# A change to a kernel

A Trainium2 kernel in Tile. Each change is traced through the code before it is run; then its result is given, and at the end why.

## The inputs

From the reference program:

~~~python
kernel_name = 'mk_decoder_preln_d1_seqx_r4_49a13c'
~~~

The reference program's inputs, by name, type and shape:

~~~text
x: float32 [16, 256, 256]
ctx_1024: float32 [16, 256, 256]
mask_1x1xSxS2_ik0: int32 [1, 1, 256, 256]
L0_attn_Wq: float32 [256, 256]
L0_attn_Wk: float32 [256, 256]
L0_attn_Wv: float32 [256, 256]
L0_attn_Wb: float32 [256, 4]
L0_attn_wq_conv: float32 [256, 4]
L0_attn_wk_conv: float32 [256, 4]
L0_attn_wv_conv: float32 [256, 4]
L0_attn_fir_long: float32 [4, 64, 64]
L0_attn_fir_short: float32 [4, 64, 5]
L0_attn_Wg1: float32 [272, 256]
L0_attn_bg1: float32 [256]
L0_attn_Wg2: float32 [256, 4]
L0_attn_bg2: float32 [4]
L0_attn_logit_temp: float32 [1]
L0_attn_conv_res_logit: float32 [4]
L0_attn_Wres: float32 [256, 4]
L0_attn_bres: float32 [4]
L0_attn_Wog1: float32 [264, 128]
L0_attn_bog1: float32 [128]
L0_attn_Wog2: float32 [128, 1]
L0_attn_bog2: float32 [1]
L0_attn_norm_w: float32 [64]
L0_attn_Wo: float32 [256, 256]
L0_xattn_Wq: float32 [256, 256]
L0_xattn_Wk: float32 [256, 256]
L0_xattn_Wv: float32 [256, 256]
L0_xattn_Wo: float32 [256, 256]
L0_ffn_clip_x: float32 [1]
L0_ffn_clip_down: float32 [1]
L0_ffn_w_gate: float32 [704, 256]
L0_ffn_w_up: float32 [704, 256]
L0_ffn_w_down: float32 [256, 704]
~~~

## The kernel

This version passes the check below. Parts that the changes do not touch are left out, as marked.

~~~python
from contextlib import ExitStack
import numpy as np
import concourse.bass as bass
import concourse.tile as tile
from concourse import bass_isa, mybir
from concourse._compat import with_exitstack
F32 = mybir.dt.float32
BF16 = mybir.dt.bfloat16
I32 = mybir.dt.int32
AF = mybir.ActivationFunctionType
ALU = mybir.AluOpType
AX = mybir.AxisListType
DRAM = bass.MemoryType.DRAM
P = 128
B, L, D = 16, 256, 256
NT = B * L // P
NG = 4
NGR = NT // NG
H, DH = 4, 64
NU = NG * H
XH, XD = 16, 16
KL, KS = 64, 5
IFF = 704
NI = 6
FULL = IFF // P
GSTAT = 16
QC = 128
CHG = 8
MAGIC = 12582912.0
RSQRT0 = float(0x5F3759DF)
QMAX = 127.0
# ... lines 32 to 38 stand in the diff
STAT_SCALES = (0.5 / H, 1.0 / D, 1.0 / H, 1.0 / D)
C_ID, C_UP, C_SEL, C_ST, C_YM, C_EYE, N_CONST = 0, 128, 256, 320, 321, 353, 609
def const_matrices():
    p, f = np.arange(P)[:, None], np.arange(P)[None, :]
    sel = np.concatenate([2 * c + p // DH == f[:, :32] for c in range(2)], axis=1)
    stat = np.array(STAT_SCALES)[p % 4]
    ymask = (p % 32 >= 16) & (f[:, :32] < 16)
# ... lines 46 to 100 stand in the diff
    def __getattr__(self, name):
        def op(*args, **kw):
            aps = [x for x in args if hasattr(x, "tensor")]
            out = kw["out"] if "out" in kw else aps.pop(0)
            ins = aps + [x for k, x in kw.items() if hasattr(x, "tensor") and k not in ("out", "accum_out")]
            outs = [out] + [kw[k] for k in ("accum_out",) if k in kw]
            kind, n, m = self._kind, int(np.prod(out.shape[1:])), out.shape[0]
            if kind == "dve":
# ... lines 109 to 122 stand in the diff
                    pointers = len(ins) - 1
                    rate = 0.27 if narrow and out.dtype == BF16 else 0.55 if pointers < 2 else 1.05
# ... lines 125 to 131 stand in the diff
                ns = 100.0 + n * (0.85 if out.dtype == F32 else 3.5)
# ... lines 133 to 140 stand in the diff
BANK, BANK16 = "bank", "bank16"
class Need:
    def __init__(self, *what):
        self.what = what
class Line:
    def __init__(self, rank, quota, stages):
        self.rank, self.quota, self.stages = rank, quota, list(stages)
        self.ops, self.want, self.value, self.held = [], None, None, 0
class Weave:
# ... lines 150 to 157 stand in the diff
        self.lines.append(Line(rank, quota, stages))
    def grant(self, line):
# ... lines 160 to 165 left out
        left, need = len(idle) - 1, []
# ... lines 167 to 170 left out
        for short, held in sorted(need):
# ... lines 172 to 178 left out
        dtype = F32 if line.want is BANK else BF16
# ... lines 180 to 182 left out
        self.owner[i], self.last[i], self.place[name] = line, name, i
        line.held += 1
        line.value = tile_
        return True
    def tile(self, line, pool, shape, tag, dtype, bufs):
        past = self.tiles.setdefault((id(pool), tag), [])
        n = bufs or self.bufs[id(pool)]
        old = past[-n] if len(past) >= n else None
        for x in self.lines if old else ():
            for ops in x.ops:
                if not isinstance(ops, str) and any(old in op.ins + op.outs for op in ops):
                    assert x is line, tag
                    return None
        t = pool.tile(shape, dtype, tag=tag, name=tag, bufs=bufs)
        past.append(t[:].tensor.name)
        self.clock.inherit(past[-1], old)
        return t
# ... lines 200 to 228 left out
    def ready(self, line):
        engs, wrote, read = set(), set(), set()
        for i, ops in enumerate(line.ops):
# ... lines 232 to 234 left out
            ins = {x for op in ops for x in op.ins}
# ... lines 236 to 240 left out
    def run(self, *until):
        while not (until and self.done.issuperset(until)):
            n = len(self.done)
            for line in sorted(self.lines, key=lambda x: x.rank):
                self.advance(line)
            self.lines = [x for x in self.lines if x.stages or x.ops]
            if not self.lines:
                break
            best = None
            for line in self.lines:
                for i in self.ready(line):
                    op = line.ops[i][0]
                    t = self.clock.start(op) + SWITCH * self.clock.switches(op)
                    key = t // GRAIN, line.rank, i
                    if best is None or key < best[0]:
                        best = key, line, i
            if best is not None:
                self.emit(*best[1:])
# ... lines 259 to 268 stand in the diff
    te, ve, se, ge, dq = (
        Engine(e, k)
        for e, k in ((nc.tensor, "pe"), (nc.vector, "dve"), (nc.scalar, "act"), (nc.gpsimd, "pool"), (nc.sync, "dma"))
    )
    def mm(o, lhsT, rhs, start=True, stop=True):
        return te.matmul(o, lhsT=lhsT, rhs=rhs, start=start, stop=stop)
    psum = ctx.enter_context(tc.tile_pool(name="psum", bufs=1, space=bass.MemoryType.PSUM))
    weave = Weave(Clock(), psum, tc.keep_in_program_order)
    def rows(name, n):
        return bass.AP(a[name].tensor, 0, [[0, P], [1, n]])
    def need(pool, shape, tag, dtype=F32, bufs=None):
        return Need(pool, shape, tag, dtype, bufs)
    def new(*args, **kw):
        return weave.tile(None, *need(*args, **kw).what)
    def pool(stack, name, bufs=1, **kw):
        p = stack.enter_context(tc.tile_pool(name=name, bufs=bufs, **kw))
        weave.bufs[id(p)] = bufs
        return p
    cpool = pool(ctx, "const")
    dpool = pool(ctx, "dram", space=DRAM)
# ... lines 289 to 291 left out
    upper = cm[:, C_UP : C_UP + P]
    sel = cm[:, C_SEL : C_SEL + 64].rearrange("p (c o) -> p c o", c=2)
    stat = cm[:, C_ST : C_ST + 1]
    ymask = cm[:, C_YM : C_YM + 32]
# ... lines 296 to 301 stand in the diff
    nc.vector.memset(magic, MAGIC)
    def wide(ap, n):
        return ap.unsqueeze(2).to_broadcast([ap.shape[0], ap.shape[1], n])
    def every(ap, n):
        return ap.unsqueeze(1).to_broadcast([ap.shape[0], n, ap.shape[1]])
    def heads_of(ap):
        return ap.rearrange("p n (h d) -> p (n h) d", d=DH)
# ... lines 309 to 314 left out
        for _ in range(3):
# ... lines 316 to 319 left out
    def layernorm(pool, dst, src, tag):
        n = src.shape[1]
        mv = yield need(pool, [P, n, 2], tag + "mv")
        st = yield need(pool, [P, n, 6], tag + "st")
        for i in range(n):
            yield ve.bn_stats(st[:, i, :], src[:, i, :])
        for i in range(n):
            yield ve.bn_aggr(mv[:, i, :], st[:, i, :])
        r = yield need(pool, [P, n], tag + "r")
        yield ge.tensor_scalar(r, mv[:, :, 1], EPS, None, ALU.add)
        yield ge.tensor_tensor(r, r, mhalf[:, :n], ALU.pow)
        for i in range(n):
            yield ve.tensor_scalar(
                dst[:, i, :], src[:, i, :], mv[:, i, 0:1], r[:, i : i + 1], ALU.subtract, ALU.mult
            )
# ... lines 335 to 343 left out
    x_t = a["x"].rearrange("b (s p) d -> p (b s) d", p=P)
    out_t = out.rearrange("b (s p) d -> p (b s) d", p=P)
    v_d = new(dpool, [NT, P, D], "v_d")
    long_d = new(dpool, [NT, P, D], "long_d")
    short_d = new(dpool, [NT, P, D], "short_d")
    hT_d = [new(dpool, [P, 2, NG * P], f"hT_d{g}") for g in range(NGR)]
    dlt_d = [new(dpool, [P, NG, D], f"dlt_d{g}") for g in range(NGR)]
# ... lines 351 to 355 left out
    wp, a1, sm = pool(s1, "w1"), pool(s1, "a1"), pool(s1, "sm", 2)
    sv, s0 = ExitStack(), ExitStack()
    vp, a0, w5 = pool(sv, "vw"), pool(s0, "a0"), pool(s0, "w5", 2)
# ... lines 359 to 372 left out
    wbr = new(wp, [P, 2, 32], "wbr")
# ... lines 374 to 403 left out
        for w, src in loads:
# ... lines 405 to 410 left out
        yield se.activation(rsp, rsp, AF.Exp, scale=-1.0)
        yield se.activation(static, static, AF.Exp, scale=-1.0)
# ... lines 413 to 421 left out
        ps = (yield BANK16)[:, : 2 * L].rearrange("p (k q) -> p k q", k=2)
# ... lines 423 to 427 left out
    def project(name, hT, dst):
        w, cw = proj[name]
        for m in range(2):
            ps = yield BANK
            for k in range(2):
                yield mm(ps, w[:, k, m * P : (m + 1) * P], hT[:, k, :], k == 0, k == 1)
            src = ps.rearrange("p (b t) -> p b t", b=2)
            acc = dst[m]
            yield se.activation(acc, src, AF.Copy, scale=cw[:, m, 3:4])
            for d in range(1, 4):
                op = ve.scalar_tensor_tensor(
                    acc[:, :, d:], src[:, :, : L - d], cw[:, m, 3 - d : 4 - d], acc[:, :, d:], ALU.mult, ALU.add
                )
                yield op.frees(ps) if d == 3 else op
    vws = [new(vp, [P, 2, NT, QC], f"vw{q}", bufs=1) for q in range(2)]
    vTs = []
    for lane in range(2):
        vTs.append(new(a0, [P, 2, 2, DH + L], f"vT{lane}"))
        nc.gpsimd.memset(vTs[-1][:, :, :, :DH], 0.0)
    def stage_a0(g):
        tl = slice(NG * g, NG * (g + 1))
# ... lines 449 to 455 stand in the diff
        vT = vTs[g % 2]
        yield from project("v", hT, [vT[:, m, :, DH:] for m in range(2)])
        for m in range(2):
            yield se.activation(vT[:, m, :, DH:], vT[:, m, :, DH:], AF.Silu)
# ... lines 460 to 508 left out
    zero = new(a0, [P, NU * 32], "zero", bufs=1)
    nc.gpsimd.memset(zero, 0.0)
    u_d = new(dpool, [NU, P, 32], "u_d")
# ... lines 512 to 517 stand in the diff
        tl = slice(NG * g, NG * (g + 1))
        hT = (yield wide_tile("me")).rearrange("p (c t) -> p c t", c=2)
# ... lines 520 to 538 stand in the diff
        pn = bank[:, : NG * 96].rearrange("p (s o) -> p s o", s=NG)
        yield [te.transpose(pn[:, t, :], nz[:, t * P : (t + 1) * P], ident[:96, :96]) for t in range(NG)]
        e1 = yield need(sm, [P, NG, 2 * H], "e1")
        yield se.activation(e1, pn[:, :, 64 : 64 + 2 * H], AF.Tanh, scale=0.5)
# ... lines 543 to 568 left out
        kkT = kT
        for c in range(2):
            ps = yield BANK
            yield [
                te.transpose(ps[:, t * P : (t + 1) * P], kks[t % 2][:, t // 2, c * P : (c + 1) * P], ident)
                for t in range(NG)
# ... lines 575 to 589 stand in the diff
    def delta_2(g, st):
        at = yield need(a1, [P, 3 * 256], "blocks")
        ar, x16, up = (at[:, i * 256 : i * 256 + 256].rearrange("p (r i) -> p r i", i=16) for i in range(3))
# ... lines 593 to 595 left out
        for j in range(15):
            n = 15 - j
            shape = [P, j + 1, n]
# ... lines 599 to 610 left out
    def delta_3(g, st):
        tl = slice(NG * g, NG * (g + 1))
        qT, kkT, ng, y3 = st["qT"], st["kkT"], st["ng"], st["y3"]
        vv = yield need(a1, [P, NG, D], "vv")
        yield dq.dma_start(vv, v_d[tl].rearrange("n p d -> p n d"))
        ma = (yield wide_tile("ma")).rearrange("p (j u f) -> p j u f", j=2, f=32)
        u32, t32 = ma[:, 0], ma[:, 1]
        yield dq.dma_start(u32, u_d.rearrange("u p f -> p u f"))
# ... lines 619 to 633 stand in the diff
        qss = [slice(32 * q, 32 * q + 32) for q in range(4)]
        ps = (yield BANK).rearrange("p (u f) -> p u f", u=NU)
        for u in range(NU):
            yield [mm(ps[qs, u, :], ng[qs, u, qs], t32[qs, u, :]) for qs in qss]
        yield ve.tensor_tensor(y4, ps, every(ymask, NU), ALU.mult).frees(ps)
        ps = (yield BANK).rearrange("p (u f) -> p u f", u=NU)
# ... lines 640 to 642 left out
        ps = (yield BANK).rearrange("p (u f) -> p u f", u=NU)
# ... lines 644 to 650 left out
        ps = (yield BANK).rearrange("p (u f) -> p u f", u=NU)
        for u in range(NU):
            yield [mm(ps[qa, u, :], u64[qb, u, 32:], y5[qb, u, :]) for qa, qb in (qss[:2], qss[2:])]
        yield ve.transpose(u64[qss[0], :, 32:], ps[qss[0]])
        yield ve.transpose(u64[qss[2], :, 32:], ps[qss[2]]).frees(ps)
        st.update(vv=vv, at=at)
# ... lines 657 to 663 stand in the diff
        mem_r, mem_s = ma[:, : 8 * DH], mb[:, 8 * DH : 12 * DH]
# ... lines 665 to 671 stand in the diff
                return (h % 2) * 8 + (2 * b + s) * 2 + h // 2
            def tok(b):
                return slice((2 * b + s) * P, (2 * b + s + 1) * P)
            if s == 0:
                r = vv.rearrange("p (b s) (h d) -> p b s h d", b=2, d=DH)[:, :, 0]
# ... lines 677 to 689 stand in the diff
            yield se.copy(y, ps).frees(ps)
            ps = (yield BANK).rearrange("p (j d) -> p j d", j=8)
            for b, h, j, *_ in chains:
# ... lines 693 to 698 left out
            if s == 0:
# ... lines 700 to 706 left out
                yield ve.tensor_tensor(
                    dlt[:, :, 0], ps, rq4[:, :, 0, :].unsqueeze(3).to_broadcast([P, 2, H, DH]), ALU.mult
                ).frees(ps)
# ... lines 710 to 728 stand in the diff
    sgu = new(cpool, [P, 2, NI], "sgu")
# ... lines 730 to 734 left out
        yield ve.tensor_reduce(sc, raw, AX.X, ALU.max, apply_absolute_value=True)
# ... lines 736 to 776 left out
    first, second = [], []
# ... lines 778 to 786 left out
    ns = D // CHG
# ... lines 788 to 797 left out
    m1, m2 = pool(s2, "m1"), pool(s2, "m2", 2)
# ... lines 799 to 811 stand in the diff
        def kind(k):
            return q[:, :, k, :]
# ... lines 814 to 820 stand in the diff
        yield ge.tensor_tensor(t, t, t, ALU.mult)
        yield ve.scalar_tensor_tensor(kind(1), by(t), 16.0, by(sqs), ALU.mult, ALU.add)
        yield ge.tensor_tensor(by(t), kind(0), kind(0), ALU.mult)
        yield ve.scalar_tensor_tensor(by(sqs), by(t), 16.0, kind(1), ALU.mult, ALU.add)
        yield ve.tensor_scalar(t, sqs, 1e-30, None, ALU.add)
        rs = yield from rsqrt(m1, t, tag + "rs")
# ... lines 827 to 853 stand in the diff
            mc = slice(m * P, (m + 1) * P)
            for k in range(2):
                yield mm(ps, wg1[:, k, mc], hT[:, k, :], k == 0, False)
# ... lines 857 to 859 left out
        ps = bank[:, : NG * 4].rearrange("p (n k) -> p n k", n=NG)
# ... lines 861 to 863 left out
        pr = yield need(m2, [P, NG, 4], "pr")
# ... lines 865 to 874 left out
        yield ve.tensor_reduce(red, pr, AX.X, ALU.add)
        yield ve.reciprocal(red, red)
        yield ve.tensor_tensor(pr, pr, wide(red, 4), ALU.mult)
# ... lines 878 to 901 stand in the diff
            yield mm(ps[:, i : i + 1], ogT[:, i * P : (i + 1) * P], wog2)
        og = yield need(m2, [P, NG], "og")
        yield se.activation(og, ps[:, :NG], AF.Exp, bias=nbog2, scale=-1.0).frees(ps)
# ... lines 905 to 910 left out
        yield ve.tensor_scalar(f, f, 1.0 / DH, EPS, ALU.mult, ALU.add)
        rf = yield from rsqrt(m2, f, "rf")
        yield ve.tensor_tensor(f3, rf.rearrange("p (n h) -> p n h", h=H), wide(og, H), ALU.mult)
# ... lines 914 to 930 stand in the diff
    w4, c2, c3 = pool(s2, "w4"), pool(s2, "c2", 2), pool(s2, "c3", 6)
    HH = XH // 2
    stacks = []
# ... lines 934 to 945 left out
    def cross_1(b, st):
        xr = st["xr"]
# ... lines 948 to 951 left out
        ps = (yield BANK).rearrange("p (c t) -> p c t", c=2)
# ... lines 953 to 956 left out
        for side, (name, src, scale) in enumerate((("q", h2T, -0.25), ("k", cT, 1.0))):
            ps = (yield BANK).rearrange("p (m t) -> p m t", m=2)
# ... lines 959 to 981 stand in the diff
            for s in range(2):
                for k in range(2):
                    yield mm(ps[:, s, :], cT[:, k, s * P : (s + 1) * P], wx["v"][:, k, :], k == 0, k == 1)
# ... lines 985 to 988 left out
    def cross_2(b, m, st):
        qs, ks = stacks[(2 * b + m) % 3]
        mn = yield need(c2, [P, 2, HH], "mn", bufs=6)
        for h in range(HH):
            ps = (yield BANK).rearrange("p (i k) -> p i k", i=2)
            yield [mm(ps[:, i, :], qs[:KPARTS, h, i * P : (i + 1) * P], ks[:KPARTS, h, :]) for i in range(2)]
            for i in range(2):
                junk = yield need(c2, [P, L], "junkm", BF16, bufs=1)
# ... lines 997 to 1008 left out
        ps = yield BANK16
# ... lines 1010 to 1068 left out
    def cross_4(b, st):
        att, xr = st["att"], st["xr"]
        ps = (yield BANK).rearrange("p (c t) -> p c t", c=2)
# ... lines 1072 to 1075 left out
        ps = (yield BANK).rearrange("p (s d) -> p s d", s=2)
# ... lines 1077 to 1079 left out
        x2 = yield need(c2, [P, 2, D], "x2", bufs=1)
        yield ve.tensor_tensor(x2, ps, xr, ALU.add).frees(ps)
        tb = slice((b % 2) * 2, (b % 2) * 2 + 2)
        yield dq.dma_start(x2_d[b // 2][:, tb, :], x2)
        xn = yield need(c2, [P, 2, D], "att", bufs=1)
        yield from layernorm(c2, xn, x2, "ln3")
# ... lines 1086 to 1095 stand in the diff
        lines[1].append((f"x1{b}", (f"c{b // 2}",) + (f"z{2 * b - 3}",) * (b > 1), cross_1(b, st)))
        for m in range(2):
            u = 2 * b + m
            lines[2].append((f"z{u}", (f"x1{b}",) + (f"x3{u - 3}",) * (u > 2), cross_1b(b, m, st)))
            lines[3].append((f"x2{u}", (f"z{u}",), cross_2(b, m, st)))
# ... lines 1101 to 1107 stand in the diff
    s1.close()
    fpool, e2 = pool(ctx, "ffn"), pool(ctx, "e2", 2)
# ... lines 1110 to 1113 left out
    TB = NG * P
# ... lines 1115 to 1119 left out
        yield se.activation(cl, cl, AF.Exp, scale=-1.0)
# ... lines 1121 to 1136 left out
        yield se.activation(src, src, AF.Identity, bias=magic[: src.shape[0], :], scale=r)
# ... lines 1138 to 1148 left out
        ps = (yield BANK16).rearrange("p (c t) -> p c t", c=2)
# ... lines 1150 to 1152 left out
    def ffn_h(t):
        tok = slice(t * TB, (t + 1) * TB)
        for i in range(NI):
# ... lines 1156 to 1167 left out
            if j % 9 < 5:
                us = yield need(e2, [P, TB], "us", bufs=3)
# ... lines 1170 to 1176 left out
    def ffn_mid(sx):
        yield dq.dma_start(wdT[:, :FULL, :], wdT_d[:, :FULL, :])
        n = IFF - FULL * P
# ... lines 1180 to 1193 stand in the diff
            for s in range(2):
                i = 2 * i2 + s
                for k in range(NI):
                    n = min(P, IFF - k * P)
                    yield mm(ps[:, s, :], hq[:n, k, i * P : (i + 1) * P], wdT[:n, k, :], k == 0, k == NI - 1)
            yy = y[:, 2 * i2 : 2 * i2 + 2, :]
            yield ve.tensor_tensor(yy, ps, every(sd, 2), ALU.mult).frees(ps)
            yield ge.tensor_tensor(yy, yy, x2[:, 2 * i2 : 2 * i2 + 2, :], ALU.add)
        yield dq.dma_start(out_t[:, 4 * t : 4 * t + 4, :], y)
# ... lines 1203 to 1209 stand in the diff
    "L0_attn_Wq", "L0_attn_Wk", "L0_attn_Wv", "L0_attn_Wb", "L0_attn_wq_conv", "L0_attn_wk_conv",
    "L0_attn_wv_conv", "L0_attn_Wg1", "L0_attn_bg1", "L0_attn_Wg2", "L0_attn_bg2",
# ... lines 1212 to 1215 left out
def toeplitz(long, short):
    lag = 127 + np.arange(64)[None, :] - np.arange(P)[:, None]
    tz = []
    for taps in (long, short):
# ... lines 1220 to 1222 left out
        tz.append(padded[:, lag])
    tz = np.concatenate(tz, axis=2).reshape(D // QC, 2, QC // CHG, CHG // 2, P, P)
    return np.ascontiguousarray(tz.transpose(0, 2, 4, 1, 3, 5)).reshape(D // CHG, P, 2, CHG // 2, P)
# ... lines 1226 to 1233 stand in the diff
    arrays["consts"] = const_matrices()
    return arrays
def kernel(**inputs):
# ... lines 1237 to 1239 left out
    arrays = laid_out(inputs)
# ... lines 1241 to 1248 left out
~~~

## The check

Each version is built for the chip and then run in the instruction-level simulator with its race detector on. The run must end, and the outputs must be finite and agree with the reference within bounds. A version can fail by a data race, a semaphore race, a deadlock, NaN or inf, wrong values, a read of memory that it has not written, or a refusal by the build. The simulator fills memory that was never written with NaN and refuses most reads of bytes that still belong to an earlier tile. Tile gives a tile its slot at its first write; tiles of one tag take their slots in the order in which the code first writes them, while other ready work may be reordered; a deadlock over slots is found when the kernel is built.

## Change 1, to the kernel above

~~~diff
--- before.py
+++ after.py
@@ -32,7 +32,7 @@
 EPS = 1e-5
 MASKED = 3.0e38
 UW = P * P + P
-PARTS = ((0, 0), (0, 1), (1, 0), (1, 1), (0, 2), (2, 0))
+PARTS = ((0, 0), (1, 0), (2, 0), (0, 1), (1, 1), (0, 2))
 KPARTS = len(PARTS) * XD
 KMAX = KPARTS + 3
 STAT_ROWS = (0, 1, 3, 2)
@@ -46,55 +46,103 @@
     eye = np.broadcast_to(np.eye(16).reshape(1, 256), (P, 256))
     return np.concatenate([p == f, p <= f, sel, stat, ymask, eye], axis=1).astype(np.float32)
 class Op:
-    def __init__(self, emit, eng, ns, outs, ins, tail=0.0, table=None):
-        self.emit, self.eng, self.ns, self.tail, self.table = emit, eng, ns, tail, table
+    def __init__(self, emit, eng, ns, outs, ins, table=None):
+        self.emit, self.eng, self.ns, self.table = emit, eng, ns, table
         self.outs = [x.tensor.name for x in outs]
         self.ins = [x.tensor.name for x in ins]
-        self.freed = ()
+        self.freed = self.cells = ()
     def frees(self, *banks):
         self.freed = [x.tensor.name for x in banks]
         return self
+def lag(by, eng):
+    if by == "dma":
+        return 0.0
+    if by == "pool":
+        return 70.0
+    return 200.0 if by == "pe" or eng == "pe" else 145.0
 class Clock:
     def __init__(self):
-        self.free = dict.fromkeys(("pe", "dve", "act", "pool", "dma"), 0.0)
+        self.free = dict.fromkeys(("pe", "dve", "act", "pool", "dma", "bus"), 0.0)
         self.wrote, self.read, self.table, self.busy = {}, {}, None, {}
+        self.recent = []
+        self.cells = [0.0] * 16
     def start(self, op):
         t = self.free[op.eng]
         for xs, same in ((op.ins, op.eng == "pe"), (op.outs, True)):
             for x in xs:
                 end, by = self.wrote.get(x, (0.0, ""))
                 if by != op.eng or not same:
-                    t = max(t, end + (200.0 if by == "pe" else 130.0))
+                    t = max(t, end + lag(by, op.eng))
         for x in op.outs:
             for by, end in self.read.get(x, {}).items():
                 if by != op.eng:
-                    t = max(t, end + 100.0)
+                    t = max(t, end + lag(by, op.eng))
+        for i in op.cells:
+            t = max(t, self.cells[i])
         return t
     def switches(self, op):
         return op.table is not None and op.table != self.table
     def commit(self, op, keep):
         start = self.start(op)
+        if op.eng == "pe":
+            self.warm(start, keep)
+            start = self.start(op)
         end = start + op.ns
+        if op.eng == "dma":
+            end = start + 450.0
+            self.free["bus"] = max(self.free["bus"], end + 650.0) + op.ns
         if op.eng == "pe":
+            self.recent.append((start, op.cols))
             tick = start // HAM_NS
             if self.busy.get(tick - 1, 0.0) < HAM_COLS:
                 end += op.ns
+            for i in op.cells:
+                self.cells[i] = end
             self.busy[tick] = self.busy.get(tick, 0.0) + op.cols
         if self.switches(op):
             self.table = op.table
             end += 1300.0
-        self.free[op.eng] = end
-        end += op.tail
+        self.free[op.eng] = end if op.eng != "pe" else min(end, start + 27.0)
+        if op.eng == "dma":
+            end = self.free["bus"] + 900.0
         for x in op.outs:
             self.wrote[x] = end, op.eng
             self.read.pop(x, None)
         for x in op.ins:
             self.read.setdefault(x, {})[op.eng] = end
         keep(op.emit())
+    def warm(self, until, keep):
+        t = max(self.free["pe"], *self.cells)
+        while True:
+            self.recent = [x for x in self.recent if x[0] > t - HAM_NS]
+            tick = t // HAM_NS
+            cold = self.busy.get(tick - 1, 0.0) < HAM_COLS
+            ns = FILL_N * 0.42 * (1 + cold)
+            if t + ns + FILL_MARGIN > until:
+                break
+            if sum(x[1] for x in self.recent) >= FILL_COLS:
+                t = min(t + 200.0, until)
+                continue
+            keep(self.fill())
+            self.recent.append((t, FILL_N))
+            self.busy[tick] = self.busy.get(tick, 0.0) + FILL_N
+            t += ns
+            self.free["pe"] = t
+            self.cells = [t] * 16
     def inherit(self, new, old):
         if old is not None:
             self.read[new] = {"": max([*self.read.get(old, {}).values(), self.wrote.get(old, (0.0,))[0]], default=0.0)}
 TABLES = {AF.Exp: "exp", AF.Silu: "silu", AF.Gelu: "gelu", AF.Tanh: "silu"}
+def squares(ap):
+    first = ap.offset // ap.ap[0][0] % P
+    return range(first // 32, (first + ap.shape[0] - 1) // 32 + 1)
+def run(ap):
+    n = 2 if ap.dtype == BF16 else 4
+    for step, size in reversed(ap.ap):
+        if step * (2 if ap.dtype == BF16 else 4) != n:
+            break
+        n *= size
+    return n
 class Engine:
     def __init__(self, eng, kind):
         self._eng, self._kind = eng, kind
@@ -109,14 +157,15 @@
                 n = max(n, int(np.prod(ins[0].shape[1:])))
             psum = any(x.tensor.name.startswith("bank") for x in ins)
             narrow = ins and ins[0].dtype == BF16
-            tail, table, cols = 0.0, None, 0.0
+            table, cols = None, 0.0
             if kind == "dma":
-                ns, tail = n * m * (2 if out.dtype == BF16 else 4) / 330.0, 2000.0
+                ns = n * m * (2 if out.dtype == BF16 else 4) / 360.0
+                if min(run(out), run(ins[0])) < 512:
+                    ns *= 2.0
             elif kind == "pe":
                 passes = 1 if narrow else 2 if name == "transpose" else 4
                 cols = passes * n * ins[0].shape[0] / P
-                ns = 0.42 * passes * (n / 4 if m <= 32 else max(n, m) / 2 if m <= 64 else max(n, m))
-                ns = max(ns, 27.0)
+                ns = 0.4167 * passes * max(n, m) + 2.5 * min(passes, 2)
             elif kind == "dve":
                 rate = {"tensor_tensor_reduce": 1.07, "reciprocal": 6.3}.get(name, 1.05)
                 if name in ("tensor_scalar", "tensor_copy") and not psum:
@@ -125,7 +174,7 @@
                 ns = 65.0 + n * rate + 60.0 * (name == "scalar_tensor_tensor" and len(ins) > 2)
             elif kind == "act":
                 ptrs = sum(hasattr(kw.get(k), "tensor") for k in ("bias", "scale"))
-                ns = (50.0 if psum else 95.0) + 94.0 * ptrs + n * (1.5 if "accum_out" in kw else 0.83)
+                ns = (50.0 if psum else 95.0) + 94.0 * ptrs + n * (1.2 if "accum_out" in kw else 0.83)
                 if name == "activation":
                     table = TABLES.get(args[2])
             elif name == "tensor_scalar":
@@ -133,8 +182,10 @@
             else:
                 ns = 100.0 + n * (165.0 if args[-1] is ALU.pow else 2.05)
             f = getattr(self._eng, name)
-            op = Op(lambda: f(*args, **kw), kind, ns, outs, ins, tail, table)
+            op = Op(lambda: f(*args, **kw), kind, ns, outs, ins, table)
             op.cols = cols
+            if kind == "pe":
+                op.cells = [4 * i + j for i in squares(ins[0]) for j in squares(out)]
             return op
         return op
 HAM_NS, HAM_COLS = 3413.0, 3060.0
@@ -150,8 +201,8 @@
     def __init__(self, clock, psum, keep):
         self.clock, self.psum, self.keep = clock, psum, keep
         self.lines, self.done = [], set()
-        self.owner = dict.fromkeys(range(8))
-        self.last = dict.fromkeys(range(8))
+        self.owner = dict.fromkeys(range(7))
+        self.last = dict.fromkeys(range(7))
         self.place = {}
         self.tiles, self.bufs = {}, {}
     def add(self, rank, quota, *stages):
@@ -259,10 +310,17 @@
             else:
                 assert len(self.done) > n, "no line can go on"
 WINDOW = 12
+FILL_N = 128
+FILL_COLS = 5000.0
+FILL_MARGIN = 100.0
 SWITCH = 600.0
-A0_RANK, D1_RANK, D3_RANK, F_RANK = 1, 3, 2, 0
-RANKS = 1, 3, 2, 4, 6, 5
-GRAIN = 60.0
+A0_RANK = 1
+D1_RANK = 3
+D3_RANK = 2
+F_RANK = 0
+RANKS = 1, 3, 2, 4, 6, 5, 1
+QUOTAS = 2, 2, 1, 3, 4, 2, 1
+GRAIN = 20.0
 @with_exitstack
 def decoder_kernel(ctx: ExitStack, tc: tile.TileContext, a: dict, out: bass.AP):
     nc = tc.nc
@@ -296,6 +354,10 @@
     eye16 = cm[:, C_EYE : C_EYE + 256]
     ident16 = new(cpool, [P, P], "ident16", BF16)
     nc.vector.tensor_copy(ident16, ident)
+    fill = psum.tile([P, 512], F32, tag="fill", name="fill")
+    def filler():
+        return nc.tensor.matmul(fill[:, :FILL_N], lhsT=ident16, rhs=ident16, start=True, stop=True)
+    weave.clock.fill = filler
     mhalf = new(cpool, [P, NG], "mhalf")
     nc.vector.memset(mhalf, -0.5)
     magic = new(cpool, [P, 1], "magic")
@@ -449,7 +511,7 @@
         lane = str(g % 2)
         xt = yield need(a0, [P, NG, D], "xt" + lane)
         yield dq.dma_start(xt, x_t[:, tl, :])
-        yield from layernorm(sm, xt, xt, "ln1" + lane)
+        yield from layernorm(a0, xt, xt, "ln1" + lane)
         hT = yield need(a0, [P, 2, NG * P], "hT0" + lane)
         yield from to_channels(hT, xt, NG)
         yield dq.dma_start(hT_d[g], hT)
@@ -512,6 +574,7 @@
     nc.sync.dma_start(u_d.rearrange("u p f -> p u f"), zero.rearrange("p (u f) -> p u f", u=NU))
     u64 = new(a1, [P, NU, 64], "u64")
     nc.gpsimd.memset(u64, 0.0)
+    halves = slice(0, DH), slice(DH, P)
     def wide_tile(tag):
         return need(a1, [P, 2 * NG * P], tag)
     def delta_1(g, st):
@@ -520,19 +583,21 @@
         yield dq.dma_start(hT, hT_d[g])
         kT = yield need(a1, [P, 2, NG * P], "kT", bufs=2)
         qT = yield need(a1, [P, 2, NG * P], "qT", bufs=2)
-        yield from project("k", hT, [kT[:, m, :].rearrange("p (b t) -> p b t", b=2) for m in range(2)])
-        yield se.activation(kT, kT, AF.Silu)
-        yield from project("q", hT, [qT[:, m, :].rearrange("p (b t) -> p b t", b=2) for m in range(2)])
-        yield se.activation(qT, qT, AF.Silu)
+        for name, t_ in (("k", kT), ("q", qT)):
+            yield from project(name, hT, [t_[:, m, :].rearrange("p (b t) -> p b t", b=2) for m in range(2)])
+            yield se.activation(t_, t_, AF.Silu)
         ng = yield need(a1, [P, NU, P], "ng", bufs=2)
         sq = ng.rearrange("p u t -> p (u t)").rearrange("p (j c t) -> p j c t", j=2, c=2)
-        ps = yield BANK
-        for k in range(2):
-            yield mm(ps[2 * 32 : 3 * 32, :], wbr[:, k, :], hT[:, k, :], k == 0, k == 1)
         for j, t_ in enumerate((kT, qT)):
             yield se.activation(sq[:, j], t_, AF.Square)
-            for c in range(2):
-                yield mm(ps[32 * j : 32 * j + 32, :], sel[:, c, :], sq[:, j, c, :], c == 0, c == 1)
+        ps = yield BANK
+        for c in range(2):
+            yield [
+                mm(ps[32 * j : 32 * j + 32, :], lhsT, rhs, c == 0, c == 1)
+                for j, (lhsT, rhs) in enumerate(
+                    ((sel[:, c, :], sq[:, 0, c, :]), (sel[:, c, :], sq[:, 1, c, :]), (wbr[:, c, :], hT[:, c, :]))
+                )
+            ]
         nz = (yield need(a1, [P, 3 * 256], "blocks"))[:96, : NG * P]
         yield se.activation(nz, ps[:96, :], AF.Identity, bias=nbias).frees(ps)
         bank = yield BANK
@@ -575,15 +640,17 @@
             ]
             yield se.copy(kkT[:, c, :], ps).frees(ps)
         for i in range(2):
+            pss = [(yield BANK), (yield BANK)]
+            for s in range(2):
+                for c in range(2):
+                    kc = kkT[:, c, (2 * i + s) * P : (2 * i + s + 1) * P]
+                    yield [
+                        mm(pss[par][:, (2 * s + c) * P : (2 * s + c + 1) * P], kc[pr], kc[pr])
+                        for par, pr in enumerate(halves)
+                    ]
             for par in range(2):
-                pr = slice(par * DH, (par + 1) * DH)
                 us = slice(par * 8 + i * 4, par * 8 + i * 4 + 4)
-                ps = (yield BANK).rearrange("p (u t) -> p u t", u=4)
-                for s in range(2):
-                    for c in range(2):
-                        kc = kkT[pr, c, (2 * i + s) * P : (2 * i + s + 1) * P]
-                        yield mm(ps[:, 2 * s + c, :], kc, kc)
-                yield se.mul(ng[:, us, :], ps, -1.0).frees(ps)
+                yield se.mul(ng[:, us, :], pss[par].rearrange("p (u t) -> p u t", u=4), -1.0).frees(pss[par])
         g_d = yield need(dpool, [NU * UW], "g_d", bufs=2)
         yield dq.dma_start(bass.AP(g_d.tensor, g_d.offset, [[P, P], [UW, NU], [1, P]]), ng)
         st.update(qT=qT, kk=kks[0], kkT=kkT, ng=ng, y3=y3, g_d=g_d)
@@ -619,15 +686,18 @@
         yield ge.tensor_tensor(heads_of(vv), heads_of(vv), wide(y3[:, 2, :], DH), ALU.mult)
         at = (yield need(a1, [P, NU * P], "at")).rearrange("p (u t) -> p u t", u=NU)
         for i in range(2):
+            pss = [(yield BANK), (yield BANK)]
+            for s in range(2):
+                for c in range(2):
+                    ts = slice((2 * i + s) * P, (2 * i + s + 1) * P)
+                    yield [
+                        mm(pss[par][:, (2 * s + c) * P : (2 * s + c + 1) * P], kkT[pr, c, ts], qT[pr, c, ts])
+                        for par, pr in enumerate(halves)
+                    ]
             for par in range(2):
-                pr = slice(par * DH, (par + 1) * DH)
                 us = slice(par * 8 + i * 4, par * 8 + i * 4 + 4)
-                ps = (yield BANK).rearrange("p (u t) -> p u t", u=4)
-                for s in range(2):
-                    for c in range(2):
-                        ts = slice((2 * i + s) * P, (2 * i + s + 1) * P)
-                        yield mm(ps[:, 2 * s + c, :], kkT[pr, c, ts], qT[pr, c, ts])
-                yield ve.tensor_tensor(at[:, us, :], ps, every(upper, 4), ALU.mult).frees(ps)
+                ps = pss[par].rearrange("p (u t) -> p u t", u=4)
+                yield ve.tensor_tensor(at[:, us, :], ps, every(upper, 4), ALU.mult).frees(pss[par])
         yield ve.transpose(t32.rearrange("p u f -> p (u f)"), u32.rearrange("p u f -> p (u f)"))
         mb = (yield wide_tile("mb")).rearrange("p (j u f) -> p j u f", j=2, f=32)
         y4, y5 = mb[:, 0], mb[:, 1]
@@ -657,7 +727,7 @@
     def delta_4(g, st):
         qT, kk, kkT, ng, vv, at = (st[n] for n in ("qT", "kk", "kkT", "ng", "vv", "at"))
         rq = st["y3"][:, 0, :]
-        dlt = (yield wide_tile("mc")).rearrange("p (b s h d) -> p b s h d", b=2, s=2, h=H)
+        dlt = vv.rearrange("p (b s) (h d) -> p b s h d", b=2, h=H)
         vv5 = vv.rearrange("p (b s) (c e d) -> p b s c e d", b=2, c=2, e=2)
         rq4 = rq.rearrange("p (b s h) -> p b s h", b=2, s=2)
         ma, mb = (yield wide_tile("ma")), (yield wide_tile("mb"))
@@ -665,7 +735,7 @@
         y = ma[:, 8 * DH :].rearrange("p (j d) -> p j d", d=DH)
         az = mb[:, : 8 * DH].rearrange("p (j d) -> p j d", d=DH)
         state = mem_s.rearrange("p (b c d) -> p b c d", b=2, c=2)
-        lo, hi = slice(0, DH), slice(DH, P)
+        lo, hi = halves
         chains = [(b, h, b * H + h, (h % 2) * DH, h // 2) for b in range(2) for h in range(H)]
         for s in range(2):
             def unit(b, h):
@@ -677,13 +747,17 @@
             else:
                 r = mem_r.rearrange("p (b h d) -> p b h d", b=2, h=H)
                 r5 = r.rearrange("p b (c e) d -> p b c e d", e=2)
+                pss = [(yield BANK), (yield BANK)]
+                for b in range(2):
+                    for c in range(2):
+                        j = (2 * b + c) * DH
+                        yield [
+                            mm(pss[par][:, j : j + DH], kkT[pr, c, tok(b)], state[pr, b, c, :])
+                            for par, pr in enumerate(halves)
+                        ]
                 for par in range(2):
-                    pr = slice(par * DH, (par + 1) * DH)
-                    ps = (yield BANK)[:, : 4 * DH].rearrange("p (b c d) -> p b c d", b=2, c=2)
-                    for b in range(2):
-                        for c in range(2):
-                            yield mm(ps[:, b, c, :], kkT[pr, c, tok(b)], state[pr, b, c, :])
-                    yield ve.tensor_tensor(r5[:, :, :, par], vv5[:, :, 1, :, par], ps, ALU.subtract).frees(ps)
+                    ps = pss[par][:, : 4 * DH].rearrange("p (b c d) -> p b c d", b=2, c=2)
+                    yield ve.tensor_tensor(r5[:, :, :, par], vv5[:, :, 1, :, par], ps, ALU.subtract).frees(pss[par])
             ps = (yield BANK).rearrange("p (j d) -> p j d", j=8)
             for b, h, j, *_ in chains:
                 yield [mm(ps[hs, j, :], u64[hs, unit(b, h), :], r[hs, b, h, :]) for hs in (lo, hi)]
@@ -710,19 +784,23 @@
             else:
                 d5 = dlt[:, :, 1].rearrange("p b (c e) d -> p b c e d", e=2)
                 r5 = rq4[:, :, 1, :].rearrange("p b (c e) -> p b c e", e=2)
+                pss = [(yield BANK), (yield BANK)]
+                for b in range(2):
+                    for c in range(2):
+                        j = (2 * b + c) * DH
+                        outs = [pss[par][:, j : j + DH] for par in range(2)]
+                        yield [
+                            mm(outs[par], qT[pr, c, tok(b)], state[pr, b, c, :], True, False)
+                            for par, pr in enumerate(halves)
+                        ] + [
+                            mm(outs[par], at[:, unit(b, 2 * c + par), :], y[:, b * H + 2 * c + par, :], False, True)
+                            for par in range(2)
+                        ]
                 for par in range(2):
-                    pr = slice(par * DH, (par + 1) * DH)
-                    ps = (yield BANK)[:, : 4 * DH].rearrange("p (b c d) -> p b c d", b=2, c=2)
-                    for b in range(2):
-                        for c in range(2):
-                            h = 2 * c + par
-                            yield [
-                                mm(ps[:, b, c, :], qT[pr, c, tok(b)], state[pr, b, c, :], True, False),
-                                mm(ps[:, b, c, :], at[:, unit(b, h), :], y[:, b * H + h, :], False, True),
-                            ]
+                    ps = pss[par][:, : 4 * DH].rearrange("p (b c d) -> p b c d", b=2, c=2)
                     yield ve.tensor_tensor(
                         d5[:, :, :, par], ps, r5[:, :, :, par].unsqueeze(3).to_broadcast([P, 2, 2, DH]), ALU.mult
-                    ).frees(ps)
+                    ).frees(pss[par])
         yield dq.dma_start(dlt_d[g], dlt.rearrange("p b s h d -> p (b s) (h d)"))
     wguT_d = new(dpool, [2, P, 2, IFF], "wguT_d", BF16)
     wdT_d = new(dpool, [P, NI, D], "wdT_d", BF16)
@@ -799,13 +877,14 @@
     def head_stats(srcs, st, tag):
         n = len(srcs)
         m = n * NG
-        bn = (yield need(m1, [P, 4 * NG * H, 6], "bn"))[:, : m * H, :]
-        for i in range(NG):
-            for j, src in enumerate(srcs):
+        bn = yield need(m1, [P, m * H, 6], tag + "bn")
+        for j, load in enumerate(srcs):
+            src = yield from load()
+            for i in range(NG):
                 u = i * n + j
                 for hd in range(H):
                     yield ve.bn_stats(bn[:, u * H + hd, :], heads_of(src)[:, i * H + hd, :])
-                junk = yield need(m1, [P, D], "junk", BF16)
+                junk = yield need(m1, [P, D], tag + "junk", BF16)
                 yield se.activation(junk, src[:, i, :], AF.Abs, accum_out=st[:, u, 3:4])
         me, mo, de, do = (bn[:, :, i] for i in (1, 4, 2, 5))
         q = yield need(m1, [P, m, 3, H], tag + "q")
@@ -814,7 +893,7 @@
         def by(ap):
             return ap.rearrange("p (n h) -> p n h", h=H)
         t = yield need(m1, [P, m * H], tag + "t")
-        sqs = yield need(m2, [P, m * H], tag + "sqs")
+        sqs = yield need(m1, [P, m * H], tag + "sqs")
         yield ge.tensor_tensor(t, me, mo, ALU.subtract)
         yield ge.tensor_tensor(sqs, de, do, ALU.add)
         yield ge.tensor_tensor(kind(0), by(me), by(mo), ALU.add)
@@ -827,27 +906,32 @@
         yield ve.tensor_tensor(kind(2), by(sqs), by(rs), ALU.mult)
         yield ve.tensor_reduce(st[:, :, :3], q, AX.X, ALU.add)
         return sqs
-    def over_tokens(st, n):
+    def over_tokens(t, st):
+        n = st.shape[2]
         ps = yield BANK
         yield [te.transpose(ps[:n, i * P : (i + 1) * P], st[:, i, :], ident) for i in range(NG)]
-        t = yield need(m1, [n, NG * P], "stT")
         yield se.copy(t, ps[:n, :]).frees(ps)
-        return t
+    def loader(g, src, tag, bufs):
+        def load():
+            t = yield need(m1, [P, NG, D], tag, bufs=bufs)
+            yield dq.dma_start(t, src[g] if src is dlt_d else src[NG * g : NG * (g + 1)].rearrange("n p d -> p n d"))
+            return t
+        return load
+    def stage_cs(g, st):
+        gst = yield need(m2, [P, NG, 4, 4], "gst")
+        srcs = [loader(g, src, "src", 2) for src in (short_d, long_d, dlt_d, v_d)]
+        yield from head_stats(srcs, gst.rearrange("p t n k -> p (t n) k"), "g")
+        st["gst"] = gst
     def stage_ca(g, st):
         tl = slice(g * NG, (g + 1) * NG)
-        loaded = []
-        for name, src in (("short", short_d), ("lng", long_d), ("v", v_d)):
-            t = yield need(m1, [P, NG, D], name)
-            yield dq.dma_start(t, src[tl].rearrange("n p d -> p n d"))
-            loaded.append(t)
-        short, lng, v = loaded
-        dlt = yield need(m1, [P, NG, D], "dlt")
-        yield dq.dma_start(dlt, dlt_d[g])
         hT = yield need(m1, [P, 2, NG * P], "hTc")
         yield dq.dma_start(hT, hT_d[g])
-        gst = yield need(m2, [P, NG, 4, 4], "gst")
-        yield from head_stats([short, lng, dlt, v], gst.rearrange("p t n k -> p (t n) k"), "g")
-        gstT = yield from over_tokens(gst.rearrange("p t n k -> p t (n k)"), GSTAT)
+        o = yield from loader(g, short_d, "o", 1)()
+        lng = yield from loader(g, long_d, "mix", 2)()
+        dlt = yield from loader(g, dlt_d, "mix", 2)()
+        gst = st["gst"]
+        gstT = yield need(m1, [GSTAT, NG * P], "gstT")
+        yield from over_tokens(gstT, gst.rearrange("p t n k -> p t (n k)"))
         gT = yield need(m1, [P, 2, NG * P], "gT")
         for m in range(2):
             ps = yield BANK
@@ -878,24 +962,27 @@
         cs = yield need(m2, [P, NG, H], "cs")
         yield ve.tensor_tensor(cs, rgate[:, tl, :], every(static, NG), ALU.mult)
         yield ve.tensor_tensor(cs, cs, wide(pr[:, :, 0], H), ALU.add)
-        o = short
-        yield ge.tensor_tensor(heads_of(o), heads_of(short), wide(cs.rearrange("p n h -> p (n h)"), DH), ALU.mult)
-        for k, src in ((1, lng), (2, dlt), (3, v)):
+        yield ge.tensor_tensor(heads_of(o), heads_of(o), wide(cs.rearrange("p n h -> p (n h)"), DH), ALU.mult)
+        for k, src in ((1, lng), (2, dlt), (3, None)):
+            if src is None:
+                src = yield from loader(g, v_d, "mix", 2)()
             for i in range(NG):
                 yield ve.scalar_tensor_tensor(
                     o[:, i, :], src[:, i, :], pr[:, i, k : k + 1], o[:, i, :], ALU.mult, ALU.add
                 )
-        xt = yield need(m1, [P, NG, D], "lng")
-        yield dq.dma_start(xt, x_t[:, tl, :])
         st8 = yield need(m2, [P, NG, 2, 4], "st8")
         yield ge.tensor_copy(st8[:, :, 1, :], gst[:, :, 3, :])
-        oss = yield from head_stats([o], st8[:, :, 0, :], "o")
-        ostT = yield from over_tokens(st8.rearrange("p t n k -> p t (n k)"), 8)
+        def made():
+            yield from ()
+            return o
+        oss = yield from head_stats([made], st8[:, :, 0, :], "o")
+        gT = yield need(m1, [P, 2, NG * P], "gT")
+        ostT, ogT = gT[:8, 0, :], gT[:, 1, :]
+        yield from over_tokens(ostT, st8.rearrange("p t n k -> p t (n k)"))
         ps = yield BANK
         for k in range(2):
             yield mm(ps, wog1[:, k, :], hT[:, k, :], k == 0, False)
         yield mm(ps, wog1s, ostT, False, True)
-        ogT = (yield need(m1, [P, 2, NG * P], "gT"))[:, 0, :]
         yield se.activation(ogT, ps, AF.Gelu, bias=bog1).frees(ps)
         ps = yield BANK
         for i in range(NG):
@@ -914,17 +1001,18 @@
         yield ge.tensor_tensor(heads_of(o), heads_of(o), wide(f, DH), ALU.mult)
         oT = yield need(m1, [P, 2, NG * P], "gT")
         yield from to_channels(oT, o, NG)
-        st["oT"], st["xt"] = oT, xt
+        st["oT"] = oT
     def stage_cb(g, st, states):
-        oT, xt = st["oT"], st["xt"]
+        oT = st["oT"]
         xr = yield need(m2, [P, NG, D], "xr")
+        yield dq.dma_start(xr, x_t[:, NG * g : NG * (g + 1), :])
         for i in range(NG // 2):
             ps = (yield BANK).rearrange("p (s d) -> p s d", s=2)
             for s in range(2):
                 for k in range(2):
                     j = 2 * i + s
                     yield mm(ps[:, s, :], oT[:, k, j * P : (j + 1) * P], wo[:, k, :], k == 0, k == 1)
-            op = ve.tensor_tensor(xr[:, 2 * i : 2 * i + 2, :], ps, xt[:, 2 * i : 2 * i + 2, :], ALU.add)
+            op = ve.tensor_tensor(xr[:, 2 * i : 2 * i + 2, :], ps, xr[:, 2 * i : 2 * i + 2, :], ALU.add)
             yield op.frees(ps)
         for i in range(2):
             states[2 * g + i]["xr"] = xr[:, 2 * i : 2 * i + 2, :]
@@ -959,23 +1047,24 @@
             for m in range(2):
                 for k in range(2):
                     yield mm(ps[:, m, :], wx[name][:, k, m * P : (m + 1) * P], src[:, k, :], k == 0, k == 1)
-            part = yield need(c2, [P, 3, 2, L], "parts", BF16)
+            part = yield need(c2, [P, 2, 3, L], "parts", BF16)
             rest = yield need(c2, [P, 2, L], ("h", "rest")[side], bufs=1)
-            yield se.activation(part[:, 0], ps, AF.Copy, scale=scale)
-            yield ve.scalar_tensor_tensor(rest, ps, scale, part[:, 0], ALU.mult, ALU.subtract).frees(ps)
-            yield ge.tensor_scalar(part[:, 1], rest, 1.0, None, ALU.mult)
-            yield ge.tensor_tensor(part[:, 2], rest, part[:, 1], ALU.subtract)
-            parts_d = yield need(dpool, [3, 2, P, L], f"parts_d{side}", BF16, bufs=2)
-            yield dq.dma_start(parts_d.rearrange("j m p l -> p (j m) l"), part.rearrange("p j m l -> p (j m) l"))
+            yield se.activation(part[:, :, 0], ps, AF.Copy, scale=scale)
+            yield ve.scalar_tensor_tensor(rest, ps, scale, part[:, :, 0], ALU.mult, ALU.subtract).frees(ps)
+            yield ge.tensor_scalar(part[:, :, 1], rest, 1.0, None, ALU.mult)
+            yield ge.tensor_tensor(part[:, :, 2], rest, part[:, :, 1], ALU.subtract)
+            parts_d = yield need(dpool, [2, 3, P, L], f"parts_d{side}", BF16, bufs=2)
+            yield dq.dma_start(parts_d.rearrange("m j p l -> p (m j) l"), part.rearrange("p m j l -> p (m j) l"))
             st["parts", side] = parts_d
         st["cT"] = cT
     def cross_1b(b, m, st):
-        for side in range(2):
-            for j, pq in enumerate(PARTS):
-                yield dq.dma_start(
-                    stacks[(2 * b + m) % 3][side][16 * j : 16 * j + 16],
-                    st["parts", side][pq[side], m].rearrange("(h d) l -> d h l", d=XD),
-                )
+        row = 0
+        for n in (3, 2, 1):
+            rows_ = slice(row, row + n * XD)
+            src = [st["parts", side][m].rearrange("j (d h) l -> j d (h l)", d=XD) for side in range(2)]
+            yield dq.dma_start(stacks[(2 * b + m) % 3][0][rows_].rearrange("p h l -> p (h l)"), src[0][:n].rearrange("j d x -> (j d) x"))
+            yield dq.dma_start(stacks[(2 * b + m) % 3][1][rows_].rearrange("p h l -> p (h l)"), src[1][3 - n].unsqueeze(0).to_broadcast([n, XD, HH * L]))
+            row += n * XD
         if m == 0:
             cT, V = st["cT"], vaugs[b % 2]
             ps = (yield BANK).rearrange("p (s d) -> p s d", s=2)
@@ -1086,10 +1175,11 @@
         yield ve.tensor_reduce(xmax[:, 2 * b : 2 * b + 2], xn, AX.X, ALU.max, apply_absolute_value=True)
         yield dq.dma_start(xn_d[b // 2][:, tb, :], xn)
     states = [{} for _ in range(B)]
-    lines = [[] for _ in range(6)]
+    lines = [[] for _ in range(7)]
     for g in range(NGR):
         st = {}
-        lines[0].append((f"ca{g}", (f"d{g}",), stage_ca(g, st)))
+        lines[6].append((f"cs{g}", (f"d{g}",) + (f"ca{g - 2}",) * (g > 1), stage_cs(g, st)))
+        lines[0].append((f"ca{g}", (f"cs{g}",), stage_ca(g, st)))
         lines[0].append((f"c{g}", (f"x5{2 * g - 3}",) * (g > 1), stage_cb(g, st, states)))
     for b in range(B):
         st = states[b]
@@ -1101,7 +1191,7 @@
             lines[4].append((f"x3{u}", (f"x2{u}",) + (f"x4{b - 1}",) * (b > 0), cross_2b(b, m, st)))
         lines[5].append((f"x4{b}", (f"x3{2 * b + 1}",), cross_3(b, st)))
         lines[5].append((f"x5{b}", (), cross_4(b, st)))
-    for rank, quota, line in zip(RANKS, (2, 2, 1, 3, 4, 2), lines):
+    for rank, quota, line in zip(RANKS, QUOTAS, lines):
         weave.add(rank, quota, *line)
     weave.run()
     s2.close()
@@ -1180,14 +1270,17 @@
         yield dq.dma_start(wdT[:n, FULL, :], wdT_d[:n, FULL, :])
         sx["h"] = yield from act_scale(hmax, "L0_ffn_clip_down", "qh")
         yield ve.tensor_scalar(sd, sd, sx["h"][0], None, ALU.mult)
-    def ffn_out(t, sx):
+    def ffn_q(t, sx):
         tok = slice(t * TB, (t + 1) * TB)
         x2 = yield need(e2, [P, NG, D], "x2l", bufs=3)
         yield dq.dma_start(x2, x2_d[t])
-        hq = yield need(e2, [P, NI, TB], "hq", BF16)
+        hq = yield need(e2, [P, NI, TB], "hq", BF16, bufs=3)
         rh, n = sx["h"][1], IFF - FULL * P
         yield from quantise(hq[:n, FULL, :], hff[:n, FULL, tok], rh[:n, :])
         yield from quantise(hq[:, :FULL, :], hff[:, :FULL, tok], rh)
+        sx[t] = x2, hq
+    def ffn_out(t, sx):
+        x2, hq = sx[t]
         y = yield need(e2, [P, NG, D], "y")
         for i2 in range(2):
             ps = (yield BANK).rearrange("p (s d) -> p s d", s=2)
@@ -1203,7 +1296,8 @@
     sx = {}
     weave.add(0, 2, ("fi", (), ffn_in(sx)), *[(f"fx{g}", (), ffn_x(g, sx)) for g in range(NGR)])
     weave.add(1, 6, *[(f"fh{g}", (f"fx{g}",), ffn_h(g)) for g in range(NGR)], ("fm", (), ffn_mid(sx)))
-    weave.add(2, 3, *[(f"fo{g}", ("fm",), ffn_out(g, sx)) for g in range(NGR)])
+    weave.add(3, 0, *[(f"fq{g}", ("fm",) + (f"fo{g - 3}",) * (g > 2), ffn_q(g, sx)) for g in range(NGR)])
+    weave.add(2, 3, *[(f"fo{g}", (f"fq{g}",), ffn_out(g, sx)) for g in range(NGR)])
     weave.run()
 _AS_GIVEN = [
     "x", "mask_1x1xSxS2_ik0",
@@ -1226,8 +1320,10 @@
 def laid_out(inputs):
     arrays = {n: np.ascontiguousarray(inputs[n]) for n in _AS_GIVEN}
     arrays["ctxT"] = np.ascontiguousarray(np.asarray(inputs["ctx_1024"]).reshape(B * L, D).T)
+    order = np.arange(D).reshape(2, XH // 2, XD).transpose(0, 2, 1).ravel()
     for n in "qkvo":
-        arrays[f"xW{n}"] = np.ascontiguousarray(np.asarray(inputs[f"L0_xattn_W{n}"]).T)
+        w = np.asarray(inputs[f"L0_xattn_W{n}"]).T
+        arrays[f"xW{n}"] = np.ascontiguousarray(w[:, order] if n in "qk" else w)
     arrays["firs"] = toeplitz(
         np.asarray(inputs["L0_attn_fir_long"]).reshape(D, KL), np.asarray(inputs["L0_attn_fir_short"]).reshape(D, KS)
     )
~~~

### Trace

1. Hunks in order.
 - PARTS is reordered (still six pairs).
 - `Op`, `Clock`, `Engine`: cost model, `cells`, and `warm`, which emits filler matmuls.
 - `Weave` has 7 banks instead of 8; the ranks and `QUOTAS` have seven entries.
 - `fill` PSUM tile, matmul of `ident16`.
 - `layernorm(a0, ...)` replaces `sm`.
 - `delta_1`: the `wbr`/`sel` matmuls are interleaved; two banks `pss` for `ng`.
 - `delta_3`: two banks for `at`.
 - `delta_4`: `dlt` becomes a view of `vv`; paired banks in `s == 1`.
 - `head_stats` loads by source; `sqs` moves to `m1`; `over_tokens` writes a given tile.
 - `stage_cs` is split from `stage_ca`; tags `src`, `o`, `mix`, `gstT`, `gT`. `xr` is loaded in `stage_cb`.
 - `parts_d` becomes [2, 3, P, L]; `cross_1b` uses four-dimensional sources and broadcasts.
 - `ffn_q` is split from `ffn_out`, `hq` bufs=3.
 - `xWq`/`xWk` columns are permuted.

2. Filler. Seven bank tags plus `fill` [P, 512] F32 (2 KiB) make eight banks, which is all of PSUM. `fill` is only written, by TensorE, and never read, so its contents matter to nobody. `ident16` is written by `nc.vector.tensor_copy(ident16, ident)` before any weave run. `warm` ends: each trip either adds `ns` to `t` or moves `t` by 200 up to `until`, and at `until` the break test holds.

3. `squares`. Does the index stay in range? The first partition is taken modulo 128, so the squares are 0..3 and `4 * i + j` is at most 15, against 16 cells. `ins[0]` is `lhsT` for `matmul` and the data for `transpose`. `run` only reads `ap.ap` and `ap.dtype`. Neither touches the operands of the emitted instructions.

4. `delta_1` norms. `ps[0:32]`, `ps[32:64]`, `ps[64:96]` each receive c=0 with start and c=1 without, interleaved in one bank. Could the second start clear the first group's bits? The Trainium skill's PSUM page makes a zero region the bank times the written quadrants, and each output fills a different quadrant. All three use K=128, so there is no row-tile conflict. `sq` for both j is written before these reads. Closed by the output rows `32 * j : 32 * j + 32`.

5. Row-tile pairs. `kc[pr]` on partitions 0:64 and 64:128 are different row tiles that may run together. The PSUM page warns of two row tiles in one bank; here par=0 goes to `pss[0]` and par=1 to `pss[1]`, two banks. Columns for s=0,c=0 are 0:128, and for s=1,c=1 384:512, matching the later "p (u t)" view with u = 2s+c. Each matmul starts and stops, so nothing later accumulates there.

6. `delta_4`, `s == 1` output. For b=0,c=0: start on `outs[0]`, start on `outs[1]`, then the full-K addition to each. `outs[par]` is columns 0:64 of its own bank. The next (0,1) start clears the bits of the bank, but group (0,0) is already closed. For (1,1), j=192, columns 192:256. The unit and y indices use h = 2c+par as before. The half-K and full-K writes to a bank share row groups, and the half-K writes of one bank are always the same half.

7. Two banks held at once: does the quota of the delta lines permit it? Their `weave.add` calls are in left-out lines 778 to 786, and `grant` is mostly left out. The printed `left, need` fragment looks like a claim check. The printed lines cannot settle it; nothing printed refuses a second bank.

8. `dlt` over `vv`. At s=0, `r` is vv's slice 0, read by the `u64` matmuls; the write to `dlt[:, :, 0]` comes at the end of that trip, after `y` was derived. At s=1, `vv5[:, :, 1]` is read into `mem_r` before `d5` writes slice 1. `d5` never touches slice 0. The final DMA reads every (b, s, h, d) written. The next group's `vv` load reuses a slot of bufs 1, and Tile orders that.

9. `stage_cs` against `stage_ca`. Tags are prefixed "g" and "o", so the lines do not share `bn`, `junk`, `q`, `t`, `sqs`. `gst` has two slots: cs0 and cs1 are free, cs2 waits for `ca0`, cs3 for `ca1`; the last reader `st8` copy lies in ca. No assertion `x is line` arises. `src` has two slots for four loads in sequence, each consumed before the next-but-one is requested. `loader` tests `src is dlt_d`, the list itself, and so picks `src[g]`.

10. `mix`: lng, dlt, then v, which takes lng's slot after lng's multiply-adds have been yielded. The `tile` method returns None while ops with `old` are pending in the same line. `gT` is requested three times with one slot; the second holds `ostT` on 8 partitions and `ogT`, both consumed before `oT`. `gstT` is [16, 512] and `st.shape[2]` is 16, then 8. `made` is a generator thanks to `yield from ()` and returns `o`.

11. `xr` in `stage_cb` is filled by DMA before the in-place add. The slot discipline is unchanged: c2 waits for `x5{1}`, c3 for `x5{3}`.

12. Cross parts. `order` puts column m·128 + h·16 + d at position m·128 + d·8 + h, so partition p = 8d+h. In `cross_1b`, "(d h) l -> d (h l)" with d=16 gives row d, run h·256+l, matching stack [row, h, l]. The q and k weights are permuted alike; v and o are untouched. n=3: q parts 0,1,2 against k part 0, rows 0:48; n=2: q 0,1 against k 1, rows 48:80; n=1: q 0 against k 2, rows 80:96. That is exactly the new PARTS, and 96 rows equal KPARTS.

13. Is the q source mergeable? j step is 128·256 = 32768, d step 8·256 = 2048, and 16·2048 = 32768, so "(j d) x" is regular. The k source stays [n, 16, 2048] while the destination is [16n, 2048]: equal element counts, different rank. The destination keeps its partitions in dim 0, and the DMA page says a source may repeat. Whether the builder insists on equal shapes is not printed; the Trainium skill does not say. This is the main open point.

14. Writes of `part[:, :, 0]` and the rest are [P, 2, L], matching `ps` viewed "p (m t)". Store "m j p l -> p (m j) l" agrees with the tile's order.

15. FFN. `fq3` waits for `fo0`; `hq` and `x2l` have three slots, so slot 0 is free by then. `sx[t]` is set before `fo{t}` starts. Quota 0 suits a line that requests no bank. Growth is one `hq` slot, 6·512·2 = 6 KiB; the total cannot be formed.

16. Weighing. No race, stale read or wrong index was found. Riskiest is the broadcast stack load, whose contents are closed by `src[1][3 - n].unsqueeze(0).to_broadcast([n, XD, HH * L])`, with its rank mismatch and the unseen delta quotas as the remaining doubts. The forecast is a pass.

Verdict before the run: it passes the check (chance of passing: 73 in 100).

### Result

The version passed the check.

## Why change 1 passed

A near version deadlocked:

~~~text
DeadlockException: Deadlock detected!
Tile gstT_7691 (needed by I-7789, InstTensorCopy from kernel.py::185) is waiting for a slot of tag 'gstT' (without tag= or offset=, a tile's tag is its name) of pool 'm1' (bufs=1); all of that tag's slots are held by gstT_6517.
Tile bank_7811 (needed by I-7871, InstMatmult from kernel.py::185) is waiting for a slot of tag 'bank5' of pool 'psum' (bufs=1); all of that tag's slots are held by bank_7692.
If the tiles on a line above must be live at the same time, raise bufs= for their tag or give some of them another tag.
  line 1338, in kernel: with tile.TileContext(nc) as tc:
~~~

From that version to this one:

~~~diff
--- before.py
+++ after.py
@@ -312,11 +312,14 @@
 WINDOW = 12
 FILL_N = 128
-FILL_COLS = 4200.0
+FILL_COLS = 5000.0
 FILL_MARGIN = 100.0
 SWITCH = 600.0
-A0_RANK, D1_RANK, D3_RANK, F_RANK = 1, 3, 2, 0
+A0_RANK = 1
+D1_RANK = 3
+D3_RANK = 2
+F_RANK = 0
 RANKS = 1, 3, 2, 4, 6, 5, 1
 QUOTAS = 2, 2, 1, 3, 4, 2, 1
-GRAIN = 60.0
+GRAIN = 20.0
 @with_exitstack
 def decoder_kernel(ctx: ExitStack, tc: tile.TileContext, a: dict, out: bass.AP):
@@ -920,6 +923,4 @@
         yield from head_stats(srcs, gst.rearrange("p t n k -> p (t n) k"), "g")
         st["gst"] = gst
-        st["gstT"] = yield need(m1, [GSTAT, NG * P], "gstT")
-        yield from over_tokens(st["gstT"], gst.rearrange("p t n k -> p t (n k)"))
     def stage_ca(g, st):
         tl = slice(g * NG, (g + 1) * NG)
@@ -929,5 +930,7 @@
         lng = yield from loader(g, long_d, "mix", 2)()
         dlt = yield from loader(g, dlt_d, "mix", 2)()
-        gst, gstT = st["gst"], st["gstT"]
+        gst = st["gst"]
+        gstT = yield need(m1, [GSTAT, NG * P], "gstT")
+        yield from over_tokens(gstT, gst.rearrange("p t n k -> p t (n k)"))
         gT = yield need(m1, [P, 2, NG * P], "gT")
         for m in range(2):
@@ -1060,6 +1063,6 @@
             rows_ = slice(row, row + n * XD)
             src = [st["parts", side][m].rearrange("j (d h) l -> j d (h l)", d=XD) for side in range(2)]
-            for stack, part in zip(stacks[(2 * b + m) % 3], (src[0][:n], src[1][3 - n].unsqueeze(0).to_broadcast([n, XD, HH * L]))):
-                yield dq.dma_start(stack[rows_].rearrange("(j d) h l -> j d (h l)", d=XD), part)
+            yield dq.dma_start(stacks[(2 * b + m) % 3][0][rows_].rearrange("p h l -> p (h l)"), src[0][:n].rearrange("j d x -> (j d) x"))
+            yield dq.dma_start(stacks[(2 * b + m) % 3][1][rows_].rearrange("p h l -> p (h l)"), src[1][3 - n].unsqueeze(0).to_broadcast([n, XD, HH * L]))
             row += n * XD
         if m == 0:
~~~

The place that could break is `gstT`, one slot in `m1` (`bufs=1`). Here `stage_ca` both requests it and issues its gate matmuls, all on `lines[0]`, where stages run in turn. The previous group's reads are therefore yielded before the next request, and `tile` returns None while an op on `old` is pending.

The near version requested and filled `gstT` in `stage_cs`, on `lines[6]`, which may start group g+1 while `ca{g}` still has reads to yield: `(f"ca{g - 2}",)` allows two groups, matching the two `gst` slots, not one `gstT` slot. The scan in `tile` sees only ops already in `x.ops`.

The message fits. I-7789 (likely the `se.copy` in `over_tokens`) waits for the slot held by gstT_6517, and matmul I-7871 waits for `bank5`, held by bank_7692. Likely that bank holds the transposes the copy must read, and gstT_6517's remaining read is I-7871 or lies behind it on TensorE. The message names slots, not that last pair.

The deciding rule is from the code and message: a slot may pass on only after its last reader, and kept program order put the new writer first. The constants hunk also alters the schedule, and the `cross_1b` hunk changes the stack loads; no part alone is run.

On a chip. No chip run of this version is shown, and a pass in the simulator leaves that open.

The trace in hindsight. The forecast was right. Step 9 decided most: it matched the two `gst` slots to the `ca{g - 2}` wait. Step 10 gave `gstT` only its shape, [16, 512]; that its one slot is filled and read on a single line was never argued. Step 1 is false in "four-dimensional sources": `st["parts", side][m]` has three axes, and the loads pass [16n, 2048] and [n, 16, 2048]. No other number fails a recount. Step 7 rested on left-out lines, and step 15 on the unseen body of `quantise`, for a line of quota 0. The pass settles, for builder and simulator, the rank mismatch of step 13, the paired banks of step 7 and the space that step 15 could not total.

To carry over. When a producer stage moves to its own scheduling line, check each tile it hands over: the stage dependency must allow no more groups in flight than that tag has slots.
